# A change to a kernel

A Trainium2 kernel in Tile. Each change is traced through the code before it is run; then its result is given, and at the end why.

## The inputs

From the reference program:

~~~python
kernel_name = 'mk_gnn_ffn_d4_gnn_r32_202eb6'
~~~

The reference program's inputs, by name, type and shape:

~~~text
x: float32 [3125, 256]
src: int32 [50000]
dst: int32 [50000]
L0_gnn_W: float32 [256, 256]
L0_gnn_att_src: float32 [4, 64]
L0_gnn_att_dst: float32 [4, 64]
L0_gnn_bias: float32 [256]
L0_ffn_router_w: float32 [8, 256]
L0_ffn_w1: float32 [8, 256, 256]
L0_ffn_b1: float32 [8, 256]
L0_ffn_w2: float32 [8, 256, 256]
L0_ffn_b2: float32 [8, 256]
L1_gnn_W1: float32 [256, 256]
L1_gnn_a1_src: float32 [4, 64]
L1_gnn_a1_dst: float32 [4, 64]
L1_gnn_W2: float32 [256, 256]
L1_gnn_a2_src: float32 [1, 256]
L1_gnn_a2_dst: float32 [1, 256]
L1_ffn_U_i: float32 [256, 256]
L1_ffn_V_i: float32 [256, 256]
L1_ffn_b_i: float32 [256]
L1_ffn_U_f: float32 [256, 256]
L1_ffn_V_f: float32 [256, 256]
L1_ffn_b_f: float32 [256]
L1_ffn_U_c: float32 [256, 256]
L1_ffn_V_c: float32 [256, 256]
L1_ffn_b_c: float32 [256]
L1_ffn_U_o: float32 [256, 256]
L1_ffn_V_o: float32 [256, 256]
L1_ffn_b_o: float32 [256]
L2_gnn_W1: float32 [256, 256]
L2_gnn_b1: float32 [256]
L2_gnn_W2: float32 [256, 256]
L2_gnn_b2: float32 [256]
L2_gnn_W3: float32 [256, 256]
L2_gnn_b3: float32 [256]
L2_ffn_Wr: float32 [256, 8]
L2_ffn_br: float32 [8]
L2_ffn_ln_g: float32 [8, 256]
L2_ffn_ln_b: float32 [8, 256]
L2_ffn_W1: float32 [8, 256, 1024]
L2_ffn_b1: float32 [8, 1024]
L2_ffn_W2: float32 [8, 1024, 256]
L2_ffn_b2: float32 [8, 256]
L3_gnn_W: float32 [256, 256]
L3_ffn_Wg: float32 [256, 8]
L3_ffn_bg: float32 [8]
L3_ffn_W1: float32 [8, 256, 512]
L3_ffn_b1: float32 [8, 512]
L3_ffn_W2: float32 [8, 512, 256]
L3_ffn_b2: float32 [8, 256]
~~~

## The kernel

This version passes the check below. Parts that the changes do not touch are left out, as marked.

~~~python
from contextlib import ExitStack
import concourse.bass as bass
import concourse.tile as tile
from concourse import mybir
from concourse.ap import dram_disjoint_views
from concourse._compat import with_exitstack
from concourse.masks import make_identity
F32 = mybir.dt.float32
I32 = mybir.dt.int32
BF16 = mybir.dt.bfloat16
FP16 = mybir.dt.float16
AF = mybir.ActivationFunctionType
ALU = mybir.AluOpType
AX = mybir.AxisListType
PSUM = bass.MemoryType.PSUM
DRAM = bass.MemoryType.DRAM
P = 128
N = 3125
NT = 25
NP = NT * P
LAST = N - (NT - 1) * P
D = 256
KD = D // P
NH, HC = 4, 64
E = 8
EP, ET = 125, 400
DUMP = NP * NP
GRP = 5
WIN, HALF = 16, 100
CAP, RUN, PICK = 384, 32, 25
RUNS = EP * ET // RUN + 1
TILES = CAP // P
SLOTS = (2 * N + E * (P - 1)) // P
# ... lines 34 to 46 left out
class Net:
    def __init__(self, ctx, tc, w, out):
# ... lines 49 to 51 left out
        dram = ctx.enter_context(tc.tile_pool(name="dram", bufs=1, space=DRAM))
# ... lines 53 to 60 left out
        self.dis = const.tile([P, NP], F32, name="dis")
# ... lines 62 to 65 left out
        self.slots = dram.tile([E * NP, D + 1], F32, name="slots")
        self.results = dram.tile([2 * NP + SLOTS * P, D], F32, name="results")
        self.after = const.tile([P, P], F32, name="after")
        nc.gpsimd.affine_select(
            out=self.after, in_=self.ones, compare_op=ALU.is_gt, fill=0.0, base=0,
            pattern=[[1, P]], channel_multiplier=-1,
        )
        self.ct = dram.tile([DUMP + P, 1], F32, name="ct")
        self.slot_views = dram_disjoint_views(self.slots, 8)
        self.result_views = dram_disjoint_views(self.results, 4)
        self.ctm = self.ct[0:DUMP, :].rearrange("(t p d) o -> p t (d o)", p=P, d=NP)
# ... lines 77 to 87 left out
    def load_row(self, pool, name, cols):
        t = pool.tile([P, cols], F32, name=name)
        self.nc.sync.dma_start(t, self.w[name].to_broadcast([P, cols]))
        return t
    def load_x(self):
# ... lines 93 to 95 left out
        for t0 in range(0, NT - 1, 6):
            rows = xin[t0 * P : (t0 + 6) * P, :]
            nc.sync.dma_start(self.x[:, t0 : t0 + 6, :], rows.rearrange("(t p) d -> p t d", p=P))
        nc.sync.dma_start(self.x[:LAST, NT - 1, :], xin[full:N, :])
    def store_x(self, t0, n):
        nc = self.nc
        whole = min(n, NT - 1 - t0)
        if whole > 0:
            rows = self.out[t0 * P : (t0 + whole) * P, :]
            nc.sync.dma_start(
                rows.rearrange("(t p) d -> p t d", p=P), self.x[:, t0 : t0 + whole, :]
# ... lines 107 to 123 stand in the diff
        for t in range(NT):
            st = pool.tile([P, 6], F32, name="bnst")
            nc.vector.bn_stats(st, src[:, t, :])
            nc.vector.bn_aggr(mv[:, t, :], st)
        ve = pool.tile([P, NT], F32, name="ve")
        nc.vector.tensor_scalar(ve, mv[:, :, 1], EPS, None, op0=ALU.add)
# ... lines 130 to 132 left out
    def normed(self, dst, src, stats, t):
        mv, rstd = stats
        self.nc.vector.tensor_scalar(
            dst, src[:, t, :], mv[:, t, 0:1], rstd[:, t : t + 1], op0=ALU.subtract, op1=ALU.mult
# ... lines 137 to 146 left out
    def edges_by_window(self, ctx, early):
# ... lines 148 to 154 left out
        picks = c.tile([EP, ET // PICK], I32, name="picks")
# ... lines 156 to 158 left out
        runs = dram.tile([RUNS, 2 * CAP], I32, name="runs")
        nc.sync.dma_start(
            runs, bass.AP(edges.tensor, edges.offset, [[2 * RUN, RUNS], [1, 2 * CAP]])
        )
        def number(name, pattern, rows=P, to=None, channel=0):
            shape = [rows] + [size for step, size in pattern]
            t = c.tile(shape, F32, name=name)
            nc.gpsimd.iota(
                t, pattern=pattern, base=0, channel_multiplier=channel,
                allow_small_or_imprecise_dtypes=True,
            )
            if to is None:
                return t
            short = to.tile(shape, FP16, name=name + "s")
# ... lines 173 to 175 left out
        base = number("base", [[WIN * HALF, 2]], HALF, channel=WIN)
        self.keys = number("keys", [[1, NT * WIN], [0, TILES]], to=keep)
        rows32 = number("rows32", [[1, 2 * WIN], [0, 2 * TILES]], to=c)
# ... lines 179 to 184 left out
        nc.vector.tensor_tensor(
            below, pickf.unsqueeze(1).to_broadcast(three),
            starts[:EP, :].unsqueeze(2).to_broadcast(three), op=ALU.is_lt,
# ... lines 188 to 190 left out
        row = c.tile([HALF, 2], I32, name="row")
        first = c.tile([HALF, 2], F32, name="first")
# ... lines 193 to 198 left out
        nc.vector.tensor_scalar(
            first, ps[:HALF, :2], float(PICK), float(-PICK), op0=ALU.mult, op1=ALU.add
        )
        nc.vector.tensor_scalar(first, first, 0.0, None, op0=ALU.max)
        nc.vector.tensor_copy(row, first)
        nc.vector.tensor_scalar(row, row, RUN.bit_length() - 1, None, op0=ALU.logical_shift_right)
        raw = c.tile([HALF, 2, CAP, 2], I32, name="raw")
        for i in range(2):
            nc.gpsimd.indirect_dma_start(
                out=raw[:, i].rearrange("p e c -> p (e c)"), out_offset=None, in_=runs,
                in_offset=bass.IndirectOffsetOnAxis(ap=row[:, i : i + 1], axis=0),
            )
        sides = [HALF, 2, CAP]
        part = c.tile(sides, I32, name="part")
# ... lines 213 to 220 left out
        for i in range(2):
            nc.vector.tensor_scalar(
                rel[:, i], rel[:, i], base[:, i : i + 1], None, op0=ALU.subtract
# ... lines 224 to 226 left out
        nc.vector.scalar_tensor_tensor(
            inside, rel, float(WIN), inside, op0=ALU.is_lt, op1=ALU.mult
        )
        key = c.tile(sides, F32, name="key")
        nc.vector.scalar_tensor_tensor(key, high, float(WIN), rel, op0=ALU.mult, op1=ALU.add)
        for t in (key, rel):
            nc.vector.scalar_tensor_tensor(t, t, 1.0, inside, op0=ALU.add, op1=ALU.mult)
            nc.vector.tensor_scalar(t, t, -1.0, None, op0=ALU.add)
        turned = []
        for name, of in (("relt", rel), ("lowt", low), ("keyt", key)):
            to = (keep if name != "relt" else c).tile([P, 2 * HALF, TILES], FP16, name=name)
            for i in range(2):
# ... lines 239 to 244 left out
                nc.scalar.copy(
                    to[:, i * HALF : (i + 1) * HALF, :],
                    pt[:, : TILES * HALF].rearrange("p (j w) -> p w j", w=HALF),
                )
            turned.append(to)
# ... lines 250 to 252 left out
        nc.vector.tensor_scalar(out, odd, 0.0, float(WIN), op0=ALU.is_ge, op1=ALU.mult)
# ... lines 254 to 258 left out
        for q0 in range(0, HALF, quarter):
            hot = c.tile(four, BF16, name=f"same{q0 // quarter % 2}")
            nc.vector.tensor_tensor(
                hot, pairs[:, q0 : q0 + quarter].unsqueeze(2).to_broadcast(four),
                rows32.unsqueeze(1).to_broadcast(four), op=ALU.is_equal,
# ... lines 264 to 276 left out
        self.left = keep.tile([1, 1], I32, name="left")
        nc.vector.tensor_scalar(
            self.left, pm[:1, :1], -1.0, float(EP * ET), op0=ALU.mult, op1=ALU.add
        )
        self.roots(c, psum)
    def roots(self, c, psum):
# ... lines 283 to 285 left out
        for t0, n in spans(4):
            pr = psum.tile([P, 512], F32, name="tabp")
            for j in range(n):
                nc.tensor.transpose(
                    pr[:, j * P : (j + 1) * P],
                    root[:, t0 + j : t0 + j + 1].to_broadcast([P, P]), self.ident,
                )
            nc.scalar.copy(self.dis[:, t0 * P : (t0 + n) * P], pr[:, : n * P])
    def table(self):
        nc = self.nc
        with ExitStack() as ctx:
# ... lines 297 to 303 left out
            for w0 in range(0, 2 * HALF, block):
                n = min(block, 2 * HALF - w0)
                cols = out.tile([P, NT, block * WIN], F32, name="cols")
                for w in range(w0, w0 + n):
                    if w % few == 0:
                        four = [P, few, P, TILES]
                        lo = lows.tile(four, BF16, name="lo")
                        nc.vector.tensor_tensor(
                            lo, self.lowt[:, w : w + few, :].unsqueeze(2).to_broadcast(four),
                            self.keys[:, :P, :].unsqueeze(1).to_broadcast(four), op=ALU.is_equal,
                        )
                    if w % two == 0:
                        four = [P, two, keys, TILES]
                        hi = hot.tile(four, BF16, name="hi")
                        nc.vector.tensor_tensor(
                            hi, self.keyt[:, w : w + two, :].unsqueeze(2).to_broadcast(four),
                            self.keys.unsqueeze(1).to_broadcast(four), op=ALU.is_equal,
# ... lines 321 to 334 left out
    def table_again(self):
        again = self.nc.values_load(self.left[0:1, 0:1], min_val=0, max_val=EP * ET)
# ... lines 337 to 339 left out
    def zero_table(self):
        nc = self.nc
        with ExitStack() as ctx:
            z = self.pool(ctx, "zero", 1).tile([P, NP], F32, name="z")
# ... lines 344 to 347 left out
    def build_table(self):
        nc = self.nc
        with ExitStack() as ctx:
# ... lines 351 to 353 left out
            si = c.tile([EP, ET], I32, name="si")
            di = c.tile([EP, ET], I32, name="di")
            nc.sync.dma_start(si, self.w["src"].rearrange("(p t) -> p t", t=ET))
            nc.sync.dma_start(di, self.w["dst"].rearrange("(p t) -> p t", t=ET))
            before = c.tile([P, P], F32, name="before")
            nc.gpsimd.affine_select(
                out=before, in_=self.ones, compare_op=ALU.is_gt, fill=0.0, base=0,
                pattern=[[-1, P]], channel_multiplier=1,
            )
            dump = c.tile([P, 1], F32, name="dump")
            nc.gpsimd.iota(
                dump, pattern=[[0, 1]], base=DUMP, channel_multiplier=1,
                allow_small_or_imprecise_dtypes=True,
# ... lines 367 to 378 left out
            for t0 in range(0, ET, 4):
# ... lines 380 to 393 left out
                if (t0 + 4) % block == 0:
                    b = slice(t0 + 4 - block, t0 + 4)
                    first = wk.tile([EP, block], F32, name="first")
# ... lines 397 to 401 left out
            for t in range(ET):
                nc.gpsimd.indirect_dma_start(
                    out=self.ct,
                    out_offset=bass.IndirectOffsetOnAxis(ap=idx[:, t : t + 1], axis=0),
                    in_=cnt[:, t : t + 1],
                    in_offset=None,
                    compute_op=ALU.add,
                )
    def degrees(self, ctx, c, wk, di):
# ... lines 411 to 413 left out
        iota = c.tile([P, P], F32, name="iota")
        nc.gpsimd.iota(
            iota, pattern=[[1, P]], base=0, channel_multiplier=0,
            allow_small_or_imprecise_dtypes=True,
# ... lines 418 to 429 left out
        for t0 in range(0, ET, eight):
            hot = []
            for part, size in zip(parts, (NT, P)):
                three = [EP, eight, size]
                to = wk.tile(three, BF16, name=f"hot{size}")
# ... lines 435 to 460 left out
    def attention_weights(self, pool, name, att, nh):
# ... lines 462 to 464 left out
        for i, a in enumerate(att):
            row = self.load_row(pool, a, D)
            prod = pool.tile([P, KD, nh, D // nh], F32, name=a + "prod")
            nc.vector.tensor_mul(
                prod.rearrange("p k h c -> p k (h c)"), wt[:, :, :D],
                row.unsqueeze(1).to_broadcast([P, KD, D]),
# ... lines 471 to 480 left out
    def prepare(self, pool, psum, name, nh, hv):
# ... lines 482 to 491 left out
        nc.vector.tensor_scalar(diag, self.ident[:nh, :nh], top, None, op0=ALU.mult)
# ... lines 493 to 495 left out
        m = most.unsqueeze(1).to_broadcast(three)
# ... lines 497 to 507 left out
        for t0, n in spans(5):
            vals = hv[:, t0 : t0 + n, :D].rearrange("p t (h c) -> p t h c", h=nh)
            nc.vector.tensor_mul(
                vals, vals,
                small[:, t0 : t0 + n, :].unsqueeze(3).to_broadcast([P, n, nh, D // nh]),
            )
        return small, source, target
    def sweep(self, ctx, name, nh, psum, source, target, begin, step, finish):
# ... lines 516 to 520 left out
        def target_rows(t0, n):
            q = qpool.tile([P, nh, wide * P], F32, name="q")
            for h in range(nh):
                pq = psum.tile([P, 512], F32, name="tp")
                for j in range(n):
                    nc.tensor.transpose(
                        pq[:, j * P : (j + 1) * P],
                        target[:, t0 + j, h : h + 1].to_broadcast([P, P]), self.ident,
# ... lines 529 to 533 left out
        for i, (t0, n) in enumerate(chunks):
# ... lines 535 to 537 left out
            for s in range(NT):
                v = []
                for h in range(nh):
                    if h % two == 0:
                        pair = vpool.tile([P, two, wide * P], F32, name="v")
                    to = pair[:, h % two, :w]
                    nc.vector.scalar_tensor_tensor(
                        to, q[:, h, :w], source[:, s, h : h + 1], cols[s],
                        op0=ALU.max, op1=ALU.mult,
                    )
                    v.append(to)
# ... lines 549 to 559 left out
    def missed(self, pool, psum, name, den, need):
# ... lines 561 to 563 left out
        nc.vector.tensor_scalar(low, den, TINY, None, op0=ALU.is_gt)
        nc.vector.tensor_scalar(low, low, -1.0, 1.0, op0=ALU.mult, op1=ALU.add)
        nc.vector.tensor_mul(low, low, need.unsqueeze(2).to_broadcast([P, NT, nh]))
        count = pool.tile([P, 1], F32, name=name + "count")
        nc.vector.tensor_reduce(count, low, AX.XY, ALU.add)
        pc = psum.tile([P, 512], F32, name="tp")
        nc.tensor.matmul(pc[:1, :1], count, self.ones[:, 0:1], start=True, stop=True)
        return pc[:1, :1]
    def attend4(self, ctx, name, psum, hv, loops, need, done, ready=None):
# ... lines 573 to 586 left out
        def step(acc, s, v):
            first, last, w = s == 0, s == NT - 1, v[0].shape[-1]
            for h in range(nh):
                r = h % 2 * HC
                nc.tensor.matmul(
                    acc[h // 2][r : r + HC, :w], hv[:, s, h * HC : (h + 1) * HC], v[h],
                    start=first, stop=last, tile_position=(0, r),
                )
            for h in range(nh):
                r = h * 32
                nc.tensor.matmul(
                    acc[2][r : r + 32, :w], small[:, s, h : h + 1].to_broadcast([P, 32]), v[h],
                    start=first, stop=last, tile_position=(0, r),
                )
        def finish(t0, n, acc):
# ... lines 602 to 616 left out
            def rows(j):
# ... lines 618 to 633 left out
            pieces = [sums]
            for j in range(n):
                more = []
                pieces.append(lambda j=j, more=more: more.extend(rows(j) or []))
                pieces += [lambda i=i, more=more: more[i]() if i < len(more) else None
                           for i in range(2)] if not loops else []
            if ready:
                pieces += ready(psum, t0, n)
            return pieces
# ... lines 643 to 671 left out
    def gnn0(self, experts):
        nc, x = self.nc, self.x
        with ExitStack() as ctx:
# ... lines 675 to 678 left out
            bad = c.tile([1, 1], I32, name="g0bad")
            with ExitStack() as inner:
                early = inner.enter_context(ExitStack())
                self.edges_by_window(inner, early)
                self.load_x()
                pc = self.pool(early, "g0proj", 1)
                pw = self.pool(early, "g0projwork", 3)
                psum = self.pool(early, "g0projps", 4, space=PSUM)
# ... lines 687 to 693 stand in the diff
                    self.normed(xn, x, stats, t)
                    xt = pw.tile([P, KD, P], F32, name="xt")
                    self.transposed(psum, xt, xn)
                    nc.vector.scalar_tensor_tensor(
                        x[:, t, :], x[:, t, :], -1.0, xn, op0=ALU.add, op1=ALU.add
                    )
# ... lines 700 to 704 left out
            def done(t, num, inv):
                rows = wk.tile([P, NH, HC], F32, name="rows")
                for h in range(NH):
                    nc.scalar.mul(rows[:, h, :], num[:, h, :], inv[:, h : h + 1])
                r = rows.rearrange("p h c -> p (h c)")
# ... lines 710 to 731 left out
    def gnn1(self):
# ... lines 733 to 735 left out
        with ExitStack() as ctx:
            c = self.pool(ctx, "g1const", 1)
            need = c.tile([P, NT], F32, name="need")
            nc.vector.tensor_scalar(need, self.deg, 1.0, None, op0=ALU.is_gt)
            bad = c.tile([1, 2], F32, name="g1bad")
            badi = c.tile([1, 1], I32, name="g1badi")
# ... lines 742 to 745 left out
            with ExitStack() as first:
                c1 = self.pool(first, "g1const1", 1)
                wk = self.pool(first, "g1work", 2)
                hv1 = c1.tile([P, NT, D + 2 * NH], F32, name="g1ahv")
                with ExitStack() as inner:
                    pc = self.pool(inner, "g1proj", 1)
                    pw = self.pool(inner, "g1projwork", 3)
                    psum = self.pool(inner, "g1projps", 4, space=PSUM)
                    wt = self.attention_weights(
                        pc, "L1_gnn_W1", [f"L1_gnn_a1_{side}" for side in ("src", "dst")], NH
                    )
                    stats = self.norm_stats(pc, x)
# ... lines 758 to 763 left out
                psum = self.pool(first, "g1aps", 2, space=PSUM)
                def between(t, num, inv):
                    rows = wk.tile([P, NH, HC], F32, name="rows")
                    for h in range(NH):
                        nc.scalar.activation(
                            rows[:, h, :], num[:, h, :], AF.Relu, scale=inv[:, h : h + 1]
                        )
                    xt = wk.tile([P, KD, P], F32, name="ht")
                    return [
                        lambda: self.transposed(psum, xt, rows.rearrange("p h c -> p (h c)")),
                        lambda: self.values(psum, xt, wt2, hv2, t),
                    ]
                missed = self.attend4(first, "g1a", psum, hv1, False, need, between)
                nc.vector.tensor_copy(bad[:, 0:1], missed)
            def done(t, num, inv):
                nc.vector.scalar_tensor_tensor(
                    x[:, t, :], num, inv, x[:, t, :], op0=ALU.mult, op1=ALU.add
# ... lines 781 to 790 left out
    def project(self, pool, psum, xt, t, wt, att, nh, hv, scores):
# ... lines 792 to 797 left out
        for a, to in ((att[0], a_src), (att[1], a_dst)):
            prod = pool.tile([P, NH, HC], F32, name="prod")
            nc.vector.tensor_mul(prod, vals, a.rearrange("p (h c) -> p h c", c=HC))
            if nh == NH:
                nc.vector.tensor_reduce(to[:, t, :], prod, AX.X, ALU.add)
            else:
                nc.vector.tensor_reduce(to[:, t, :], prod, AX.XY, ALU.add)
        nc.vector.tensor_scalar(a_src02[:, t, :], a_src[:, t, :], -0.2, None, op0=ALU.mult)
    def attend(self, ctx, name, nh, loops, hv, scores, done):
# ... lines 807 to 815 left out
        for t0, n in spans(wide):
# ... lines 817 to 819 left out
            for s in range(NT):
                off = two.tile([P, cw], F32, name="off")
                nc.vector.tensor_scalar(
                    off[:, :w], cols[s], 0.0, NEG, op0=ALU.is_equal, op1=ALU.mult
# ... lines 824 to 841 left out
            nc.vector.scalar_tensor_tensor(tv, tv, 0.2, tv, op0=ALU.mult, op1=ALU.max)
            u = one.tile([P, 2, wide, nh], F32, name="u")
            nc.vector.tensor_sub(u[:, 0, :n, :], ad, tv)
            nc.vector.scalar_tensor_tensor(
                u[:, 1, :n, :], ad, 0.2, tv, op0=ALU.mult, op1=ALU.subtract
            )
            ub = one.tile([P, 2, nh, cw], F32, name="ub")
            for side in range(2):
                for h in range(nh):
                    pt = psum.tile([P, 512], F32, name="tp")
                    for j in range(n):
                        nc.tensor.transpose(
                            pt[:, j * P : (j + 1) * P],
                            u[:, side, j, h : h + 1].to_broadcast([P, P]),
# ... lines 856 to 859 left out
            for s in range(NT):
# ... lines 861 to 872 left out
                nc.vector.scalar_tensor_tensor(vw, rw, -1.0, vw, op0=ALU.mult, op1=ALU.max)
                nc.scalar.activation(vw, vw, AF.Exp)
                nc.vector.tensor_mul(vw, vw, cols[s].unsqueeze(1).to_broadcast([P, nh, w]))
# ... lines 876 to 883 left out
            for j in range(n):
# ... lines 885 to 893 left out
                rows = two.tile([P, NH, HC], F32, name="rows")
                nc.vector.tensor_mul(
                    rows, pt[:, :, 0:HC], den.unsqueeze(2).to_broadcast([P, NH, HC])
                )
                done(t0 + j, rows)
# ... lines 899 to 903 left out
    def gnn0_general(self):
        nc, x = self.nc, self.x
        with ExitStack() as ctx:
# ... lines 907 to 910 left out
            with ExitStack() as inner:
                pc = self.pool(inner, "gen_g0proj", 1)
                pw = self.pool(inner, "gen_g0projwork", 3)
                psum = self.pool(inner, "gen_g0projps", 4, space=PSUM)
                wt = self.load_matrix(pc, "L0_gnn_W", D)
                att = [self.load_row(pc, f"L0_gnn_att_{side}", D) for side in ("src", "dst")]
                stats = self.norm_stats(pc, x)
# ... lines 918 to 924 left out
            def done(t, rows):
                r = rows.rearrange("p h c -> p (h c)")
# ... lines 927 to 934 left out
    def gnn1_general(self):
        nc, x = self.nc, self.x
        with ExitStack() as ctx:
# ... lines 938 to 942 left out
            with ExitStack() as first:
                c1 = self.pool(first, "gen_g1const1", 1)
                hv1, scores1 = self.layer_tiles(c1, "gen_g1a", NH)
                with ExitStack() as inner:
                    pc = self.pool(inner, "gen_g1proj", 1)
# ... lines 948 to 959 left out
                def between(t, rows):
                    r = rows.rearrange("p h c -> p (h c)")
# ... lines 962 to 965 left out
                self.attend(first, "gen_g1a", NH, False, hv1, scores1, between)
            def done(t, rows):
                nc.vector.tensor_add(
                    x[:, t, :], x[:, t, :], rows.rearrange("p h c -> p (h c)")
# ... lines 970 to 1007 left out
    def gcn(self, name, weights, biases, loops, experts):
        nc, x = self.nc, self.x
        with ExitStack() as ctx:
# ... lines 1011 to 1023 left out
            else:
                some = c.tile([P, NT], F32, name="some")
                nc.vector.tensor_scalar(some, self.deg, -1.0, 0.0, op0=ALU.add, op1=ALU.is_gt)
# ... lines 1027 to 1057 left out
            def add(t, acc):
                nc.vector.scalar_tensor_tensor(
                    x[:, t, :], acc, disc[:, t : t + 1], x[:, t, :], op0=ALU.mult, op1=ALU.add
# ... lines 1061 to 1065 left out
    def recurrence(self):
        nc, x = self.nc, self.x
        Q, R, NG = 4, 32, 3
        J = D // Q
        W = NG * J
        G, L = GROUPS, CHUNK
        T = G * R * L
        with ExitStack() as ctx:
# ... lines 1074 to 1077 left out
            for q in range(Q):
                row = self.w["lstm_b"][:, q].rearrange("o g j -> o (g j)")
                nc.sync.dma_start(bs[q * R : (q + 1) * R, :], row.to_broadcast([R, W]))
            pre = c.tile([P, G, L, W], F32, name="pre")
            hist = c.tile([P, G, L, KD, R], F32, name="hist")
            ends = c.tile([P, 2, G, J], F32, name="ends")
            moved = c.tile([P, 2, G, J], F32, name="moved")
            start_t = c.tile([P, 2, KD, R], F32, name="startt")
            bad = c.tile([1, 1], I32, name="bad")
# ... lines 1087 to 1094 left out
            with ExitStack() as inner:
                wk = self.pool(inner, "lprojwork", 3)
                xt = self.pool(inner, "lprojx", 1).tile([P, KD, NP], F32, name="xt")
# ... lines 1098 to 1111 left out
            with ExitStack() as inner:
# ... lines 1113 to 1115 left out
                nc.vector.memset(ends, 0.0)
                nc.vector.memset(start_t, 0.0)
                nc.vector.memset(hist[:, :, L - 1], 0.0)
                rows = [self.ident[:, q * R : (q + 1) * R] for q in range(Q)]
                def before_h(g, s):
                    pz = psum.tile([P, W], F32, name="pz", padded_shape=[P, 512])
                    quarters(pz, rows, pre[:, g, s, :], True, False)
                    return pz
                def round_():
                    first = wk.tile([P, 2, J], F32, name="first")
                    celt = wk.tile([P, KD, R], F32, name="celt")
                    nc.vector.tensor_copy(start_t[:, 0, :, 1:], hist[:, 1, L - 1, :, 0 : R - 1])
                    nc.vector.transpose(celt.rearrange("p k r -> p (k r)"), ends[:, 1, 1, :])
                    nc.vector.tensor_copy(start_t[:, 1, :, 1:], celt[:, :, 0 : R - 1])
                    for i in range(2):
                        nc.vector.transpose(
                            first[:, i, :], start_t[:, i].rearrange("p k r -> p (k r)")
                        )
                    h = [first[:, 0, :], ends[:, 0, 0, :]]
                    cell = [first[:, 1, :], ends[:, 1, 0, :]]
# ... lines 1136 to 1160 left out
                    for g in range(G):
                        for i, now in enumerate((h[g], cell[g])):
                            nc.vector.tensor_sub(moved[:, i, g, :], now, ends[:, i, g, :])
                            nc.vector.tensor_copy(ends[:, i, g, :], now)
# ... lines 1165 to 1168 left out
                nc.vector.tensor_scalar(last, last, -1.0, 1.0, op0=ALU.mult, op1=ALU.add)
                nc.vector.tensor_mul(moved, moved, moved)
                nc.vector.tensor_scalar(moved, moved, TOL * TOL, None, op0=ALU.is_le)
                nc.vector.tensor_scalar(moved, moved, -1.0, 1.0, op0=ALU.mult, op1=ALU.add)
                nc.vector.tensor_scalar(
                    moved[:, :, 1, :], moved[:, :, 1, :], last, None, op0=ALU.mult
# ... lines 1175 to 1177 left out
                pc = pst.tile([P, 512], F32, name="pc")
                nc.tensor.matmul(pc[:1, :1], count, self.ones[:, 0:1], start=True, stop=True)
                nc.vector.tensor_copy(bad, pc[:1, :1])
# ... lines 1181 to 1187 left out
            with ExitStack() as inner:
                hall = self.pool(inner, "lall", 1).tile([P, KD, NP], F32, name="hall")
# ... lines 1190 to 1196 left out
                for t in range(NT):
                    po = psum.tile([P, 512], F32, name="po")
                    for k in range(KD):
                        nc.tensor.transpose(
                            po[:, k * P : (k + 1) * P], hall[:, k, t * P : (t + 1) * P], self.ident
                        )
                    xs = x[:, t, :].rearrange("p (q k r) -> p k q r", k=KD, r=R)
                    nc.vector.tensor_add(
                        xs, xs, po[:, :D].rearrange("p (k q r) -> p k q r", k=KD, r=R)
# ... lines 1206 to 1216 stand in the diff
        self.bias = net.load_row(c, bias, E) if bias else None
        self.b2 = net.load(c, b2, [E, D])
        self.params = net.w[name + "_params"]
        three = [P, NT, E]
        self.logits = c.tile(three, F32, name="logits")
        self.sel = c.tile(three, F32, name="sel")
        self.pos = c.tile(three, F32, name="pos")
        self.slotf = c.tile([P, NT, 2], F32, name="slotf")
        self.sloti = c.tile([P, NT, 2], I32, name="sloti")
        self.first = c.tile([P, E], F32, name="first")
# ... lines 1227 to 1232 stand in the diff
        nc.gpsimd.iota(
            self.rows_to, pattern=[[2 * P, NT], [1, 2]], base=0, channel_multiplier=2,
            allow_small_or_imprecise_dtypes=True,
        )
        self.earlier = c.tile([P, E, E], F32, name="earlier")
        nc.vector.memset(self.earlier, 0.0)
        for e in range(1, E):
            nc.vector.memset(self.earlier[:, e, 0:e], 1.0)
    def begin(self, ctx):
        self.wk = self.net.pool(ctx, self.name + "front", 2)
        self.big = self.net.pool(ctx, self.name + "frontrows", 1)
        self.nc.vector.tensor_copy(self.upto, self.first)
    def normalized(self, src, dsts):
# ... lines 1246 to 1254 left out
        for j, x in enumerate(src):
            nc.vector.tensor_scalar(
                dsts[j], x, mv[:, j, 0:1], rstd[:, j : j + 1], op0=ALU.subtract, op1=ALU.mult
            )
    def front(self, psum, t0, n):
        nc, net, wk, x = self.nc, self.net, self.wk, self.net.x
# ... lines 1261 to 1263 left out
        def norm():
            rows = got["rows"] = self.big.tile([P, 4, 2, D + 1], F32, name="rows")
            to = [rows[:, j, 0, :D] for j in range(n)]
            if self.own:
                plain = got["plain"] = self.big.tile([P, 4, D], F32, name="plain")
                self.normalized(src, [plain[:, j, :] for j in range(n)])
                self.normalized([plain[:, j, :] for j in range(n)], to)
                got["tokens"] = [plain[:, j, :] for j in range(n)]
            else:
                self.normalized(src, to)
                got["tokens"] = to
            got["xnt"] = self.big.tile([P, 4, KD, P], F32, name="xnt")
        def turn(j):
            net.transposed(psum, got["xnt"][:, j], got["tokens"][j])
            nc.scalar.copy(got["rows"][:, j, 1, :D], got["rows"][:, j, 0, :D])
            if self.keep:
                nc.vector.tensor_add(src[j], src[j], got["tokens"][j])
        def route():
# ... lines 1282 to 1287 left out
            if self.bias is not None:
                nc.vector.tensor_add(logits, scores, self.bias.unsqueeze(1).to_broadcast(three))
            else:
                nc.vector.tensor_copy(logits, scores)
            other = logits.unsqueeze(2).to_broadcast(four)
            mine = logits.unsqueeze(3).to_broadcast(four)
# ... lines 1294 to 1296 left out
            nc.vector.tensor_mul(tied, tied, self.earlier.unsqueeze(1).to_broadcast(four))
            nc.vector.tensor_tensor(ahead, other, mine, op=ALU.is_gt)
            nc.vector.tensor_add(ahead, ahead, tied)
            nc.vector.tensor_reduce(sel, ahead, AX.X, ALU.add)
            nc.vector.tensor_scalar(sel, sel, 2.0, None, op0=ALU.is_lt)
            if t0 + n == NT:
                nc.vector.tensor_mul(sel, sel, net.real[:, ts].unsqueeze(2).to_broadcast(three))
        def place():
# ... lines 1305 to 1310 left out
            for j in range(n):
                nc.vector.tensor_add(pos[:, j, :], pr[:, j * E : (j + 1) * E], self.upto)
                nc.vector.tensor_add(
                    self.upto, self.upto, pr[:, w + j * E : w + (j + 1) * E]
                )
            far = float(2**17)
            slots = self.slotf[:, ts, :]
            q = wk.tile([P, 4, E], F32, name="q")[:, :n]
            nc.vector.scalar_tensor_tensor(q, pos, -far, sel, op0=ALU.add, op1=ALU.mult)
            nc.vector.tensor_reduce(slots[:, :, 0], q, AX.X, ALU.min)
            nc.vector.tensor_scalar(slots[:, :, 0], slots[:, :, 0], far, None, op0=ALU.add)
            q = wk.tile([P, 4, E], F32, name="q")[:, :n]
            nc.vector.tensor_mul(q, pos, sel)
            nc.vector.tensor_reduce(slots[:, :, 1], q, AX.X, ALU.max)
            nc.vector.tensor_copy(self.sloti[:, ts, :], slots)
            nc.vector.tensor_copy(got["rows"][:, :n, :, D], self.rows_to[:, ts, :])
        def send(j):
            t = t0 + j
            m = P if t < NT - 1 else LAST
            for r in range(2):
                nc.gpsimd.indirect_dma_start(
                    out=net.slot_views[(2 * t + r) % len(net.slot_views)],
                    out_offset=bass.IndirectOffsetOnAxis(ap=self.sloti[:m, t, r : r + 1], axis=0),
                    in_=got["rows"][:m, j, r, :], in_offset=None,
# ... lines 1335 to 1340 stand in the diff
        nc.vector.tensor_sub(count, self.upto, self.first)
        whole = pool.tile([P, E], I32, name="whole")
        nc.vector.tensor_scalar(whole, count, float(P - 1), None, op0=ALU.add)
        nc.vector.tensor_scalar(whole, whole, 7, None, op0=ALU.logical_shift_right)
        tiles = pool.tile([P, E], F32, name="tiles")
        nc.vector.tensor_copy(tiles, whole)
# ... lines 1347 to 1352 left out
        nc.gpsimd.iota(
            number, pattern=[[1, SLOTS]], base=0, channel_multiplier=0,
            allow_small_or_imprecise_dtypes=True,
        )
        experts = pool.tile([P, E], F32, name="experts")
        nc.gpsimd.iota(
# ... lines 1359 to 1369 stand in the diff
            last.unsqueeze(1).to_broadcast(three), op=ALU.is_ge,
        )
        expert = pool.tile([P, SLOTS], F32, name="expert")
        nc.vector.tensor_reduce(expert, past, AX.X, ALU.add)
        nc.vector.tensor_mul(past, past, tiles.unsqueeze(1).to_broadcast(three))
        start = pool.tile([P, SLOTS], F32, name="start")
        nc.vector.tensor_reduce(start, past, AX.X, ALU.add)
        nc.vector.tensor_tensor(
            past, expert.unsqueeze(2).to_broadcast(three),
            experts.unsqueeze(1).to_broadcast(three), op=ALU.is_equal,
        )
        nc.vector.tensor_mul(past, past, count.unsqueeze(1).to_broadcast(three))
        left = pool.tile([P, SLOTS], F32, name="left")
        nc.vector.tensor_reduce(left, past, AX.X, ALU.add)
        nc.vector.tensor_sub(start, number, start)
        nc.vector.scalar_tensor_tensor(
# ... lines 1386 to 1398 stand in the diff
            regs[:, :, 1], expert[0:1, :], float(2 * self.hid), None, op0=ALU.mult
        )
        nc.vector.tensor_scalar(start, start, float(P), None, op0=ALU.mult)
        nc.vector.scalar_tensor_tensor(
            start, expert, float(NP), start, op0=ALU.mult, op1=ALU.add
        )
        nc.vector.tensor_scalar(
            regs[:, :, 2], start[0:1, :], float(E * NP - P), None, op0=ALU.min
        )
        self.regs = regs
    def weights(self, pool):
# ... lines 1410 to 1412 left out
        if self.weighted:
# ... lines 1414 to 1416 left out
            nc.vector.tensor_sub(pr, self.logits, col.unsqueeze(2).to_broadcast(three))
# ... lines 1418 to 1422 left out
            nc.vector.tensor_mul(comb, comb, col.unsqueeze(2).to_broadcast(three))
        share = self.c.tile([P, NT, 2], F32, name="share")
        for r in range(2):
            mine = pool.tile(three, F32, name="mine")
            nc.vector.tensor_tensor(
                mine, self.pos, self.slotf[:, :, r : r + 1].to_broadcast(three), op=ALU.is_equal
# ... lines 1429 to 1432 left out
    def run(self):
        nc, net, tc, x = self.nc, self.net, self.tc, self.net.x
# ... lines 1435 to 1438 left out
        with ExitStack() as ctx:
            wp = net.pool(ctx, self.name + "weights", 1)
            sm = net.pool(ctx, self.name + "small", 1)
            w1 = wp.tile([P, E * KD * hid], F32, name="w1")
            w2 = wp.tile([P, E * nhc * D], F32, name="w2")
            for e in range(E):
                cut = slice(e * 2 * hid, (e + 1) * 2 * hid)
                nc.sync.dma_start(
                    w1[:, cut].rearrange("p (k o) -> p k o", k=KD),
                    net.w[self.names[0]][e].rearrange("(k p) o -> p k o", p=P),
                )
                nc.sync.dma_start(
# ... lines 1451 to 1456 stand in the diff
            xp = net.pool(inner, self.name + "x", 4)
            wk = net.pool(inner, self.name + "work", 2)
            psum = net.pool(inner, self.name + "ps", 2, space=PSUM)
            psh = net.pool(inner, self.name + "psh", 3, space=PSUM)
            pst = net.pool(inner, self.name + "pst", 2, space=PSUM)
            psy = net.pool(inner, self.name + "psy", 1, space=PSUM)
            state = {}
            def load(i):
# ... lines 1465 to 1468 left out
                at = nc.values_load(
                    self.regs[0:1, i, 2:3], SP_ONLY, min_val=0, max_val=E * NP - P,
                    skip_runtime_bounds_check_because="clamped on the chip",
                )
                rows = xp.tile([P, D + 1], F32, name="slots")
                nc.sync.dma_start(rows, net.slots[bass.ds(at, P), :])
                par = xp.tile([P, pcols], F32, name="par")
                nc.sync.dma_start(
                    par, self.params[bass.ds(e, 1), :, :].rearrange("e p c -> (e p) c")
                )
                state[i] = {"rows": rows, "par": par}
            def turn(i):
# ... lines 1481 to 1483 left out
                for k in range(KD):
                    nc.tensor.transpose(
                        pt[:, k * P : (k + 1) * P], st["rows"][:, k * P : (k + 1) * P], net.ident
# ... lines 1487 to 1496 left out
                to = st["to"] = wk.tile([P, 1], I32, name="to")
                mine = self.result_rows[:, i : i + 1]
                nc.vector.copy_predicated(mine, self.valid[:, i : i + 1], st["rows"][:, D : D + 1])
                nc.vector.tensor_copy(to, mine)
            def expand(i):
# ... lines 1502 to 1506 left out
                st["w1"] = w1[:, bass.ds(off, 2 * hid)]
                st["w2"] = w2[:, bass.ds(off, 2 * hid)]
# ... lines 1509 to 1531 left out
            def shrink(i):
                st = state.pop(i)
                py = psy.tile([P, 512], F32, name="py")
# ... lines 1535 to 1541 left out
                nc.gpsimd.indirect_dma_start(
                    out=net.result_views[i % len(net.result_views)],
                    out_offset=bass.IndirectOffsetOnAxis(ap=st["to"], axis=0),
                    in_=y, in_offset=None,
# ... lines 1546 to 1561 left out
            rp = net.pool(ctx, self.name + "results", 2)
            for t0, n in spans(3):
                got = rp.tile([P, 3, 2, D], F32, name="got")
                full = min(n, NT - 1 - t0)
                if full:
                    nc.sync.dma_start(
                        got[:, :full],
                        net.results[2 * t0 * P : 2 * (t0 + full) * P, :].rearrange(
# ... lines 1570 to 1572 left out
                if t0 + n == NT:
                    nc.sync.dma_start(
                        got[:LAST, n - 1],
                        net.results[2 * (NT - 1) * P : 2 * N, :].rearrange(
# ... lines 1577 to 1579 left out
                for j in range(n):
                    t = t0 + j
                    m = P if t < NT - 1 else LAST
                    for r in range(2):
                        nc.vector.scalar_tensor_tensor(
                            x[:m, t, :], got[:m, j, r, :], share[:m, t, r : r + 1], x[:m, t, :],
                            op0=ALU.mult, op1=ALU.add,
                        )
                if self.store:
                    net.store_x(t0, n)
@with_exitstack
def gnn_ffn_kernel(ctx: ExitStack, tc: tile.TileContext, w, out: bass.AP):
    net = Net(ctx, tc, w, out)
# ... lines 1593 to 1599 stand in the diff
    net.gnn1()
    net.recurrence()
    with ExitStack() as part:
        f2 = Experts(
            net, part, "f2", 1024, "L2_ffn_Wr", "L2_ffn_W1", "L2_ffn_b1", "L2_ffn_W2", "L2_ffn_b2",
            bias="L2_ffn_br", gain="L2_ffn_ln_g", shift="L2_ffn_ln_b",
# ... lines 1606 to 1610 left out
    with ExitStack() as part:
        f3 = Experts(
            net, part, "f3", 512, "L3_ffn_Wg", "L3_ffn_W1", "L3_ffn_b1", "L3_ffn_W2", "L3_ffn_b2",
            bias="L3_ffn_bg", weighted=False, store=True,
# ... lines 1615 to 1617 left out
def laid_out(inputs):
# ... lines 1619 to 1638 left out
    ):
        a[name + "_params"] = np.concatenate([a[k] for k in parts], axis=2).transpose(1, 0, 2)
    gates = "ioc"
    quarters = (4, 64)
    for part, to in (("U", "lstm_u"), ("V", "lstm_v"), ("b", "lstm_b")):
        gate = [a[f"L1_ffn_{part}_{g}"].reshape(-1, *quarters) for g in gates]
        a[to] = np.stack(gate, axis=2)
    edges = np.stack([a["src"], a["dst"]], axis=1)
# ... lines 1647 to 1650 left out
def kernel(**inputs):
# ... lines 1652 to 1665 left out
    return r.results[0]["out"]
~~~

## The check

Each version is built for the chip and then run in the instruction-level simulator with its race detector on. The run must end, and the outputs must be finite and agree with the reference within bounds. A version can fail by a data race, a semaphore race, a deadlock, NaN or inf, wrong values, a read of memory that it has not written, or a refusal by the build. The simulator fills memory that was never written with NaN and refuses most reads of bytes that still belong to an earlier tile. Tile gives a tile its slot at its first write; tiles of one tag take their slots in the order in which the code first writes them, while other ready work may be reordered; a deadlock over slots is found when the kernel is built. The race detector takes semaphore waits and drains, with what follows from them, as order. Queue order serves between TensorE's matmuls and transposes, except in the row-tile case below; on another engine it does not order a compute instruction's write after an earlier compute instruction's read, whatever the distance. It also counts as data races, when nothing orders them, two engines on one PSUM bank and 32-partition quadrant, reads included; two matmuls from different row tiles of one tiling mode into one bank and quadrant; and two Pool instructions in which different Q7 cores both read or both write the same 16 partitions, the cores being counted from each operand's start partition. A wait on an engine's compute instruction covers its earlier compute instructions. Most reads of SBUF or PSUM bytes last written under another tensor's name are refused, padding included.

## Change 1, to the kernel above

~~~diff
--- before.py
+++ after.py
@@ -107,17 +107,11 @@
             )
         if t0 + n == NT:
             nc.sync.dma_start(self.out[(NT - 1) * P : N, :], self.x[:LAST, NT - 1, :])
-    def clear_slots(self, pool):
-        nc = self.nc
+    def open_slots(self, pool):
         z = pool.tile([P, D + 1], F32, name="z")
-        nc.vector.memset(z, 0.0)
-        nc.sync.dma_start(self.results[2 * NP : 2 * NP + P, :], z[:, :D])
-        many, pieces = E * NP // P, 8
-        rows = self.slots.rearrange("(p s r) d -> p s r d", p=P, s=pieces)
-        for s in range(pieces):
-            nc.sync.dma_start(
-                rows[:, s], z.unsqueeze(1).to_broadcast([P, many // pieces, D + 1])
-            )
+        self.nc.vector.memset(z, 0.0)
+        self.nc.sync.dma_start(self.slots[0:P, :], z)
+        self.nc.sync.dma_start(self.results[2 * NP : 2 * NP + P, :], z[:, :D])
     def norm_stats(self, pool, src):
         nc = self.nc
         mv = pool.tile([P, NT, 2], F32, name="mv")
@@ -687,7 +681,7 @@
                 wt = self.attention_weights(
                     pc, "L0_gnn_W", [f"L0_gnn_att_{side}" for side in ("src", "dst")], NH
                 )
-                self.clear_slots(pc)
+                self.open_slots(pc)
                 stats = self.norm_stats(pc, x)
                 for t in range(NT):
                     xn = pw.tile([P, D], F32, name="xn")
@@ -1206,11 +1200,13 @@
                     )
 class Experts:
     def __init__(self, net, ctx, name, hid, router, w1, b1, w2, b2, bias=None, gain=None,
-                 shift=None, keep_tokens=False, weighted=True, store=False):
+                 shift=None, keep_tokens=False, weighted=True, store=False,
+                 clear=False):
         self.net, self.nc, self.tc, self.name, self.hid = net, net.nc, net.tc, name, hid
         self.names = (w1, w2)
         self.own, self.keep, self.weighted, self.store = gain is not None, keep_tokens, weighted, store
         nc = self.nc
+        self.clear = clear
         self.ctx = ctx
         c = self.c = net.pool(ctx, name + "const", 1)
         self.router = net.load_matrix(c, router, E)
@@ -1227,6 +1223,11 @@
         self.upto = c.tile([P, E], F32, name="upto")
         nc.gpsimd.iota(
             self.first, pattern=[[NP, E]], base=0, channel_multiplier=0,
+            allow_small_or_imprecise_dtypes=True,
+        )
+        self.place = c.tile([P, 1], F32, name="place")
+        nc.gpsimd.iota(
+            self.place, pattern=[[0, 1]], base=0, channel_multiplier=1,
             allow_small_or_imprecise_dtypes=True,
         )
         self.rows_to = c.tile([P, NT, 2], F32, name="rowsto")
@@ -1335,6 +1336,22 @@
                 )
         pieces = [norm] + [lambda j=j: turn(j) for j in range(n)] + [route, place]
         return pieces + [lambda j=j: send(j) for j in range(n)]
+    def clear_ends(self, pool):
+        nc, net = self.nc, self.net
+        z = pool.tile([P, D + 1], F32, name="z")
+        nc.vector.memset(z, 0.0)
+        end = pool.tile([P, E], F32, name="end")
+        to = pool.tile([P, E], I32, name="ends")
+        nc.vector.tensor_scalar(end, self.first, float(NP - 1), None, op0=ALU.add)
+        nc.vector.scalar_tensor_tensor(
+            to, self.upto, self.place, end, op0=ALU.add, op1=ALU.min
+        )
+        for e in range(E):
+            nc.gpsimd.indirect_dma_start(
+                out=net.slot_views[e % len(net.slot_views)],
+                out_offset=bass.IndirectOffsetOnAxis(ap=to[:, e : e + 1], axis=0),
+                in_=z, in_offset=None,
+            )
     def schedule(self, pool):
         nc = self.nc
         count = pool.tile([P, E], F32, name="count")
@@ -1359,11 +1376,6 @@
             experts, pattern=[[1, E]], base=0, channel_multiplier=0,
             allow_small_or_imprecise_dtypes=True,
         )
-        place = pool.tile([P, 1], F32, name="place")
-        nc.gpsimd.iota(
-            place, pattern=[[0, 1]], base=0, channel_multiplier=1,
-            allow_small_or_imprecise_dtypes=True,
-        )
         past = pool.tile(three, F32, name="past")
         nc.vector.tensor_tensor(
             past, number.unsqueeze(2).to_broadcast(three),
@@ -1386,13 +1398,16 @@
             left, start, float(-P), left, op0=ALU.mult, op1=ALU.add
         )
         self.valid = self.c.tile([P, SLOTS], I32, name="valid")
-        nc.vector.tensor_scalar(self.valid, left, place, None, op0=ALU.is_gt)
+        nc.vector.tensor_scalar(self.valid, left, self.place, None, op0=ALU.is_gt)
         self.result_rows = self.c.tile([P, SLOTS], F32, name="resultrows")
         nc.gpsimd.iota(
             self.result_rows, pattern=[[P, SLOTS]], base=2 * NP, channel_multiplier=1,
             allow_small_or_imprecise_dtypes=True,
         )
         regs = self.c.tile([1, SLOTS, 4], I32, name="regs")
+        nc.vector.scalar_tensor_tensor(
+            start, expert, float(E), start, op0=ALU.is_lt, op1=ALU.mult
+        )
         nc.vector.tensor_scalar(expert, expert, float(E - 1), None, op0=ALU.min)
         nc.vector.tensor_copy(regs[:, :, 0], expert[0:1, :])
         nc.vector.tensor_scalar(
@@ -1451,6 +1466,8 @@
                     w2[:, cut].rearrange("p (k o) -> p k o", k=nhc),
                     net.w[self.names[1]][e].rearrange("(k p) o -> p k o", p=P),
                 )
+            if self.clear:
+                self.clear_ends(sm)
             self.schedule(sm)
             share, comb = self.weights(sm)
             inner = ctx.enter_context(ExitStack())
@@ -1593,7 +1610,7 @@
     with ExitStack() as part:
         f0 = Experts(
             net, part, "f0", 256, "L0_ffn_router_w", "L0_ffn_w1", "L0_ffn_b1", "L0_ffn_w2",
-            "L0_ffn_b2", keep_tokens=True,
+            "L0_ffn_b2", keep_tokens=True, clear=True,
         )
         net.gnn0(f0)
         f0.run()
~~~

### Trace

1. Hunks in the diff's order.
 - `clear_slots` becomes `open_slots`: the eight DMAs that zeroed all of `self.slots` (E*NP = 25600 rows of 257 F32) become one DMA to `slots[0:P, :]`. The DMA to `results[2*NP:2*NP+P]` stays.
 - `gnn0` calls the new name.
 - `Experts.__init__` gains `clear=False` and `self.clear`.
 - A const tile `self.place` [128,1] F32 is filled by iota.
 - New method `clear_ends`: tiles `z` [128,257], `end` [128,8] F32, `ends` [128,8] I32, and eight indirect scatters into `net.slot_views[e]`.
 - `schedule` drops its local `place` and reads `self.place` for `valid`.
 - `schedule` multiplies `start` by `expert < E`.
 - `run` calls `clear_ends(sm)` if `self.clear`.
 - Only the `f0` constructor passes `clear=True`.

2. Does the name `self.place` collide? `def place():` in `front` is a local function reached through the list `[route, place]`, not through `self`. The tile is written in `__init__` by iota with `base=0, channel_multiplier=1`, giving p on partition p. Both printed readers come after that write. It is [P,1] F32, a legal pointer scalar for VectorE.

3. Indices of `clear_ends`. `self.first[:, e]` is 3200e on every partition. `begin` copies it to `upto`, and `place()` adds the per-tile counts, since `schedule` takes `count = upto - first`. So `to[p,e] = min(3200e + c_e + p, 3200e + 3199)`.
 - e=0, c=700: rows 700..827.
 - e=4, c=700: rows 13500..13627.
 - e=7, c=700: rows 23100..23227.
 - Largest c=3125: rows 3125..3199, with the excess partitions clamped to 3199.
 The last row is 25599, inside the tile. Token rows stop at c_e - 1, at most 3124, so the clamped row holds no token.

4. Can two of these indices coincide in one DMA? Only when c_e > 3072. The Trainium skill's page on DMA engines says one writer's data lands for a repeated row in a plain scatter. Every writer carries zeros, so the value is the same either way. With 6250 assignments over eight experts (mean 781), this needs an extreme skew.

5. Do the new scatters race with the sends? `send` uses `slot_views[(2*t+r) % 8]`; `clear_ends` uses `slot_views[e % 8]`. Views made disjoint may carry no order between them. Sends for expert e hit rows 3200e..3200e+c_e-1, and the clear starts at 3200e+c_e. Clears of two experts lie in different 3200-row regions. The bytes are disjoint, so no order is needed between different views.

6. Does `open_slots` race with the sends? Its DMA writes `self.slots[0:128]` through the parent, while f0's sends write rows 0.. through the views. The removed DMAs were parent writes too, over a superset of these rows. The new write thus adds no new kind of pair, and Tile tracks tile accesses. No printed line shows an unordered pair here.

7. Operand legality. `scalar_tensor_tensor(to, upto, place, end, add, min)` takes two SBUF tensors plus a pointer scalar, all starting at partition 0, and writes I32 from integers below 2^24. The `start` update uses `expert` and `start` in SBUF with immediate 8.0. The scatter is issued from GpSimd, where indirect DMA belongs. Growth is about 1 KiB per partition for `z` in f0, whose weights use hid 256; a space sum is not needed.

8. Which rows does f0 read? `load(i)` reads `net.slots[bass.ds(at, P), :]`, 128 rows.
 - c=700 has six tiles, the last covering 640..767. Tokens fill to 699 and zeros cover 700..827: written.
 - In general the last tile ends before c+128, and with clamping at 3199 at the latest: written.
 - An unused tile has `expert` = 8, so the new line makes `start` 0. The `min` then makes `expert` 7, and the address is 7*3200 = 22400. Rows 22400..22527 are tokens, then 128 zeros from c_7 on, and c_7 + 128 ≥ 128: written.
 Without the new line, unused tiles would have walked past expert 7's end, so that suspicion closes. f0 is sound.

9. Which rows do f2 and f3 read? The same `net.slots` serves them, since `Net.__init__` allocates it once. Their constructors are not in the diff. The keyword `clear` did not exist before, so the unprinted part of those calls cannot carry it. For them `self.clear` is False, and `if self.clear:` skips `clear_ends`.

10. Is there any other writer of the tails? Formerly every row held a value from `clear_slots` onward, so f2's partial tiles read zeros or old tokens. Now the rows of expert e written before f2's reads are: f0's tokens and zeros, up to c0_e + 128; f2's tokens, up to c2_e; and rows 0..127 of expert 0. The last tile of f2 for expert e reads up to ceil128(c2_e). The read stays within written rows only if ceil128(c2_e) ≤ c0_e + 128, or if c2_e is a multiple of 128.

11. Numbers for a failing case: c0_e = 740, c2_e = 800. f0 wrote rows 0..867 of the region and f2 wrote 0..799. f2's seventh tile reads 768..895, so rows 868..895 were never written. Around the mean of 781, any expert with c0 below 768 and c2 between 769 and 895 fails.

12. Could the counts line up so that all experts escape? The totals are both 6250, so if the counts differ, some expert has c2_e > c0_e. f0 and f2 use different routers (`L0_ffn_router_w`, `L2_ffn_Wr` with bias `L2_ffn_br`) on different x, after more layers. f3 repeats the chance with a third router. With the mean at 781, just above the 768 boundary, spreads of a few tens put experts on both sides of it. Eight experts twice over make an escape very unlikely. The exact counts cannot be formed from the printed lines.

13. What happens to such rows? The DMA in `load` reads never-written DRAM bytes, which the simulator fills with NaN. `turn` then transposes `st["rows"]`. `valid` keeps their row number out of `mine` through `copy_predicated`, so the bad rows stay at dump rows of `results` and outputs might stay finite. The read of unwritten memory still takes place, at the load or at the first use in `turn`.

14. Weighing. No race, illegal operand or address fault shows in f0. The remaining fault is the missing clear for f2 and f3: slot tails beyond f0's 128 zero rows are read without any writer. It depends on the data but is nearly certain with three routers. The forecast is a failure by a read of never-written memory, first in f2's `load`/`turn`, with NaN as the alternative form of the same event.

Verdict before the run: it reads memory that it has not written, or goes out of bounds (chance of passing: 6 in 100).

### Result

The version produced NaN or inf.

~~~text
NonfiniteError: slots_76 has 15934 nan elements, 48.4375%
~~~

## Trying a fix

Steps 9 to 11 found it. 15934 elements are 62 rows of 257, or 48.4375% of one [128, 257] load tile. The repair must run clear_ends for f2 and f3, whose counts place their own tails.

~~~diff
--- before.py
+++ after.py
@@ -1620,5 +1620,5 @@
         f2 = Experts(
             net, part, "f2", 1024, "L2_ffn_Wr", "L2_ffn_W1", "L2_ffn_b1", "L2_ffn_W2", "L2_ffn_b2",
-            bias="L2_ffn_br", gain="L2_ffn_ln_g", shift="L2_ffn_ln_b",
+            bias="L2_ffn_br", gain="L2_ffn_ln_g", shift="L2_ffn_ln_b", clear=True,
         )
         net.gcn(
@@ -1629,5 +1629,5 @@
         f3 = Experts(
             net, part, "f3", 512, "L3_ffn_Wg", "L3_ffn_W1", "L3_ffn_b1", "L3_ffn_W2", "L3_ffn_b2",
-            bias="L3_ffn_bg", weighted=False, store=True,
+            bias="L3_ffn_bg", weighted=False, store=True, clear=True,
         )
         net.gcn("g3", ["L3_gnn_W"], [], False, f3)
~~~

Each Experts now zeroes the 128 rows behind its own counts, so every partial tile ends in written rows. The new scatters touch no byte of the sends, and parent reads lie between the Experts. The main risk is space in f2: its weights take 128 KiB per partition and the clear adds about 1.1 KiB. The printed tiles suggest several KiB of room, but left-out ones count too. A pass is likely. Chance of passing: 85 in 100.

The patched version passed the check.

The run confirms that clearing behind each of the three count sets ends the NaN, and that the added tiles fit; the patched version was not run on a chip. The patch cures the fault and keeps the removal of the full zeroing. It gives up only the limit of the clear to f0. Neither keyword was tested alone, and placing the failing load in f2 remains a guess. With all three callers passing `clear=True`, removing the flag would serve equally.

## Why change 1 failed

The deciding rule comes from the stated check: the simulator fills memory that was never written with NaN, and a version can fail by reading it. Before the change, `clear_slots` gave every row of `self.slots` a value once, and that served every later phase whatever its counts.

What those rows hold on a chip is not stated. Their results go to spare rows, and whether a NaN passing through `nc.tensor.transpose` would stay in its own row was not run, so harm there is unclear.

The trace in hindsight. The forecast named the right fault; its verdict line called it an unwritten read, and the run reported it as NaN, the form that step 14 gave as the alternative. Steps 9 to 11 decided it, and they hold.

Recounting finds one aside too strong, in step 8: without the new line the k-th unused tile (k from 0) would read from row 22400 + 128k, so it starts again at expert 7's first row and passes the written rows only if expert 7's count is small.

The result settles the doubt of step 12, whether the counts might all escape, and that of step 13, how the fault would show. Step 12 rested on a guess about the router counts, and step 8's value 8 for unused tiles rested partly on left-out lines. The pass of the patched version supports steps 5 to 8 in that the scatters and their indices hold in the simulator; the `start` guard was not tested alone.

To carry over. When a one-time clear of a whole DRAM buffer is replaced by clearing only the rows after each count, check for every phase reusing the buffer that each row it reads has been written, by its own clear or by an earlier write that is sure to cover it. Each phase has its own counts, so a clear placed by another phase's counts does not give that assurance.
